# A change to a kernel

A Trainium2 kernel in raw Bass for eight cores. Each change is traced through the code before it is run; then its result is given, and at the end why.

## The inputs

From the reference program:

~~~python
kernel_name = 'mk_adaln_d1_jaxref_r8_c58ec4'
~~~

The reference program's inputs, by name, type and shape, before any split over the cores:

~~~text
L0_attn_x: float32 [8, 512, 128]
L0_attn_wq: float32 [1024, 128]
L0_attn_wk: float32 [1024, 128]
L0_attn_wv: float32 [1024, 128]
L0_attn_wo: float32 [128, 1024]
L0_ffn_g_shared: float32 [128]
L0_ffn_W1_s: float32 [2, 128, 512]
L0_ffn_b1_s: float32 [2, 512]
L0_ffn_W2_s: float32 [2, 512, 128]
L0_ffn_b2_s: float32 [2, 128]
L0_ffn_g_routed: float32 [128]
L0_ffn_W1_r: float32 [8, 128, 512]
L0_ffn_b1_r: float32 [8, 512]
L0_ffn_W2_r: float32 [8, 512, 128]
L0_ffn_b2_r: float32 [8, 128]
L0_ffn_centroids: float32 [128, 8]
L0_c: float32 [8, 128]
L0_wmod: float32 [128, 768]
~~~

## The kernel

This version passes the check below. Parts that the changes do not touch are left out, as marked.

~~~python
from contextlib import ExitStack
import concourse.bass as bass
from concourse import mybir
F32 = mybir.dt.float32
F32R = mybir.dt.float32r
ACT = mybir.ActivationFunctionType
ALU = mybir.AluOpType
AX = mybir.AxisListType
CORES = 8
P = 128
SEQ, C = 512, 128
CHUNKS, DH = 16, 64
PAIRS = CHUNKS // 2
GT = SEQ // CHUNKS
NPOS = GT * CHUNKS
GROUPS = SEQ // GT
QUADS, GQ = SEQ // P, P // GT
IT = NPOS // P
KQ = GQ * IT
TILES = QUADS * KQ
E_S, E_R, HID = 2, 8, 512
E = E_S + E_R
HT = HID // P
TOPK = 2
EPS_LN = 1e-5
EPS_RMS = float(2.0 ** -23)
EULER = 2.718281828459045
RING_S, RING_T, RING_P = 3, 2, 6
RING_H, RING_G, RING_Y, RING_W = 2, 4, 3, 2
EARLY = 6
T_LAG = 5
QK_AT, V_AT, Y_AT = (0, 4, 8, 12), (3, 7, 11, 15), (12, 13, 14, 15)
PV_AT = (12, 13, 13, 14, 16, 16, 17, 17)
O_AT = 18
TAIL, LAST_TAIL = 32, 77
LAST = 97
HALF_SEQ = SEQ // 2
E_HALVED = E_S + 1
UNITS = ([(e, h, t, HALF_SEQ) for t in (0, HALF_SEQ) for e in range(E_HALVED) for h in range(HT)]
         + [(e, h, 0, SEQ) for e in range(E_HALVED, E) for h in range(HT)])
NU, NA = len(UNITS), E_HALVED * HT
MOD_AT, MOD_STEP, SPLIT_AT, WARM = 3, 2, 14, 20
A_AT = (67, 74, 75) + tuple(range(77, 97))
ROUTE_STEP = 13
W2_LAG, SEL, Y_LAG, END = 4, -3, 5, 9
GATES_AT = NA + 9
SUMS = 1 + E_R
LOW = 32
def end_of(s):
    return NA + (E_S + s) * HT - 1
def sum_of(e):
    return max(0, e - E_S + 1)
def chain(eng, sem):
    seen = [0]
    def link(ins):
        seen[0] += 1
        ins.then_inc(sem, 1)
        eng.wait_ge(sem, seen[0])
    return link
def program(nc, dram):
    with ExitStack() as ctx:
        sem = lambda name: ctx.enter_context(nc.semaphore(name))
        sb = lambda name, shape, dt=F32: ctx.enter_context(nc.sbuf_tensor("t_" + name, shape, dt))
        psum = lambda name: ctx.enter_context(nc.psum_tensor(name, [P, 512], F32))
        ident, lower = sb("ident", [P, P]), sb("lower", [P, E_R, E_R])
        x, hT = sb("x", [P, QUADS, C]), sb("hT", [P, QUADS, P])
        mod = sb("mod", [P, 4, C])
        modT = sb("modT", [P, 3])
        unH, unL = sb("unH", [P, SEQ], F32R), sb("unL", [P, SEQ], F32R)
        wq, wk, wv, wo = (sb(name, [P, CHUNKS * DH]) for name in ("wq", "wk", "wv", "wo"))
# ... lines 71 to 76 left out
        wmod = raw[:].rearrange("p r k n -> p (r k n)")[:, 0:6 * C]
        stats, mv, rstd = sb("stats", [P, 6]), sb("mv", [P, QUADS, 2]), sb("rstd", [P, QUADS])
        sign, signT = sb("sign", [P, 2, C]), sb("signT", [P, 1])
        Q, KH, KL = (sb(name, [P, 2, GQ, NPOS], F32R) for name in ("Q", "KH", "KL"))
        V = sb("V", [P, 2, GQ, IT, DH])
        prob = sb("prob", [P, RING_P, NPOS])
        PT = sb("PT", [P, GQ, IT, NPOS])
        O = sb("O", [P, PAIRS, P])
# ... lines 85 to 87 left out
        euler, minus_half = sb("euler", [P, E_R]), sb("minus_half", [P, 1])
# ... lines 89 to 92 left out
        GH, GL = KH[:, 0], KL[:, 0]
        part, acc = PT[:, 1, 0:3, :], PT[:, 1, 3, :]
        w_late = {"w1H": Q[:, 0], "w1L": Q[:, 1], "w2H": KH[:, 1], "w2L": KL[:, 1]}
        def weights(name, e):
            return w_early[name][:, e, :] if e < EARLY else w_late[name][:, e - EARLY, :]
        bank_s = [psum("bank_s%d" % i) for i in range(RING_S)]
        bank_t = [psum("bank_t%d" % i) for i in range(RING_T)]
        bank_o, bank_qkv, bank_yu = psum("bank_o"), psum("bank_qkv"), psum("bank_yu")
        VW = IT * DH
        ps_y, ps_u = bank_yu[:, 0:C], bank_yu[:, C:2 * C]
        first_qk = (bank_qkv, bank_s[0], bank_s[1], bank_s[2])
        first_v = (bank_yu, bank_t[1], bank_t[0], bank_o)
        ps_mod, ps_modT, ps_z = bank_yu, bank_t[1][:, VW:VW + 3], (bank_o, bank_t[0], bank_t[0], bank_t[0])
        bank_h, bank_y = (bank_s[0], bank_s[1]), (bank_t[0], bank_t[1], bank_o)
        bank_g, bank_x, bank_back = (bank_qkv, bank_s[2]), bank_yu, (bank_yu, bank_s[0])
        c_loaded, small_loaded = sem("c_loaded"), sem("small_loaded")
        wmod_loaded = [sem("wmod_loaded%d" % i) for i in range(2)]
        x_loaded = [sem("x_loaded%d" % q) for q in range(QUADS)]
        wk_loaded = [sem("wk_loaded%d" % i) for i in range(2)]
        wq_loaded, wv_loaded, wo_loaded = sem("wq_loaded"), sem("wv_loaded"), sem("wo_loaded")
        expert_loaded = [sem("expert_loaded%d" % i) for i in range(RING_W)]
        const_ready, exp_c, silu_ready, modT_done, modT_ready, mod_done, mod_out, wq_ready, wo_ready = map(sem, (
            "const_ready", "exp_c", "silu_ready", "modT_done", "modT_ready", "mod_done", "mod_out", "wq_ready",
            "wo_ready"))
        mv_ready, rstd_ready, z_ready, zT_done, h_ready = map(sem, (
            "mv_ready", "rstd_ready", "z_ready", "zT_done", "h_ready"))
        qk_done, part_hi, part_lo, k_copied, v_done, v_ready = map(sem, (
            "qk_done", "part_hi", "part_lo", "k_copied", "v_done", "v_ready"))
        s_done, max_done, exp_done, rden_done, p_scaled, t_done, t_out, pv_done, o_dve, o_act, y_done = map(sem, (
            "s_done", "max_done", "exp_done", "rden_done", "p_scaled", "t_done", "t_out", "pv_done", "o_dve", "o_act",
            "y_done"))
        x_new, mv2_ready, rstd2_ready, u_ready, ms_ready, rr_ready, un_ready, x_out = map(sem, (
            "x_new", "mv2_ready", "rstd2_ready", "u_ready", "ms_ready", "rr_ready", "un_ready", "x_out"))
        unT_done, un_hi, un_lo, logit_done, logit_out, score_exp, cent_ready = map(sem, (
# ... lines 127 to 133 left out
        HALF = (slice(0, DH), slice(DH, P))
        def wait(eng, s, count):
            if count > 0:
                eng.wait_ge(s, count)
        def by_group(rows, bank):
            return bank[rows, :].rearrange("p (c g t) -> p c g t", c=4, g=GQ)
        def into_groups(buf, rows, par, half, odd):
            v = buf[rows, par, :, :].rearrange("p g (c o t) -> p o c g t", o=2, t=GT)
            return v[:, odd, 4 * half:4 * half + 4]
        def o_half(m, p, odd):
            slot = (2 * p + m) % GQ
            return (O[HALF[odd], :, slot * GT:(slot + 1) * GT],
                    bank_o[HALF[m], :].rearrange("p (c o t) -> p o c t", o=2, t=GT)[:, odd])
        def qk_bank(quad, f):
            return first_qk[f] if quad == 0 else bank_qkv
        def v_bank(quad, slot):
            return (first_v[slot] if quad == 0 else bank_qkv)[:, 0:VW]
        def tail_quad(k, offset):
            if k == LAST_TAIL + offset:
                return QUADS - 1
            q, r = divmod(k - TAIL - offset, KQ)
            return q if r == 0 and 0 <= q < QUADS - 1 else None
        def units_at(k):
            return [A_AT.index(k)] if k in A_AT else []
        def g_buffer(u):
            return prob[:, (TILES + u % RING_G) % RING_P, 0:UNITS[u][3]]
        LATE_UNITS = range(len(A_AT), NU + END)
        def pe_qk(pe, quad, f):
            w, half = (wk, wq)[f // 2], f % 2
            if quad == 0:
                pe.wait_ge(*((wk_loaded[f], 16) if f < 2 else (wq_ready, 1)))
            else:
                pe.wait_ge(v_ready, GQ * quad + f)
            pe.wait_ge(h_ready, quad + 1)
            for c in range(4):
                pair = 4 * half + c
                mm = pe.matmul(qk_bank(quad, f)[:, c * P:(c + 1) * P], w[:, pair * P:(pair + 1) * P], hT[:, quad, :],
                               start=True, stop=True)
            mm.then_inc(qk_done, 1)
        def pe_v(pe, quad, slot):
            if quad == 0 and slot == 0:
                pe.wait_ge(wv_loaded, 16)
            if quad == 0 and slot == 2:
                pe.wait_ge(h_ready, QUADS)
            if quad:
                pe.wait_ge(part_lo, 2 * (4 * quad + slot) + 2)
            rows = wv[:].rearrange("p (a c d) -> p c a d", c=4, d=DH)
            for c in range(4):
                mm = pe.matmul(v_bank(quad, slot)[c * GT:(c + 1) * GT, :], hT[:, quad, slot * GT:(slot + 1) * GT],
                               rows[:, c], start=True, stop=True, tile_position=(0, c * GT))
            mm.then_inc(v_done, 1)
        def pe_slot(pe, k):
            if k < TILES:
                quad, kq = divmod(k, KQ)
                par, slot, i = quad % 2, kq // IT, k % IT
                if kq == 0:
                    pe.wait_ge(part_lo, 8 * (quad + 1))
                    pe.wait_ge(k_copied, 64 * (quad + 1))
                wait(pe, exp_done, k - RING_S + 1)
                for part in (KH, KL):
                    mm = pe.matmul(bank_s[k % RING_S][:], Q[:, par, slot, i * P:(i + 1) * P], part[:, par, slot, :],
                                   start=(part is KH), stop=(part is KL))
                mm.then_inc(s_done, 1)
                if quad + 1 < QUADS and kq in V_AT:
                    pe_v(pe, quad + 1, V_AT.index(kq))
            kt = k - T_LAG
            if 0 <= kt < TILES:
                pe.wait_ge(p_scaled, kt + 1)
                wait(pe, t_out, kt - RING_T + 1)
                for a in range(IT):
                    mm = pe.transpose(bank_t[kt % RING_T][:, a * P:(a + 1) * P],
                                      prob[:, kt % RING_P, a * P:(a + 1) * P], ident[:])
                mm.then_inc(t_done, 1)
            for j, at in enumerate(PV_AT):
                p, r = divmod(k - at, 8)
                if r == 0 and 0 <= p < GROUPS // 2:
                    pe_pv(pe, p, j)
            quad, kq = divmod(k, KQ)
            if quad + 1 < QUADS and kq in QK_AT:
                pe_qk(pe, quad + 1, QK_AT.index(kq))
            quad, kq = k // KQ - 1, k % KQ
            if kq in Y_AT and 0 <= quad < QUADS:
                if kq == Y_AT[0]:
                    pe.wait_ge(o_dve, 4 * (quad + 1))
                    pe.wait_ge(o_act, 4 * (quad + 1))
                    wait(pe, logit_out, quad)
                    pe.wait_ge(wo_ready, 2)
                done = 2 * Y_AT.index(kq)
                for c in range(done, done + 2) if quad < QUADS - 1 else range(PAIRS) if done == 0 else ():
                    mm = pe.matmul(ps_y, O[:, c, :], wo[:, c * C:(c + 1) * C], start=(c == 0), stop=(c == PAIRS - 1),
                                   skip_group_check=True)
                if kq == Y_AT[-1 if quad < QUADS - 1 else 0]:
                    mm.then_inc(y_done, 1)
            quad = tail_quad(k, 6)
            if quad is not None:
                pe.wait_ge(un_ready, quad + 1)
                wait(pe, logit_out, quad)
                pe.transpose(ps_u, unq[:], ident[:]).then_inc(unT_done, 1)
            quad = tail_quad(k, 9)
            if quad is not None:
                if quad == 0:
                    pe.wait_ge(cent_ready, 1)
                pe.wait_ge(un_lo, quad + 1)
                cols = slice(quad * P, (quad + 1) * P)
                for n, (un, ce) in enumerate(((unH, centH), (unL, centH), (unH, centL))):
                    mm = pe.matmul(ps_u[:, 0:E_R], un[:, cols], ce[:], start=(n == 0), stop=(n == 2),
                                   skip_group_check=True)
                mm.then_inc(logit_done, 1)
            for u in units_at(k):
                pe_unit(pe, u)
# ... lines 244 to 258 left out
        def pe_unit(pe, u):
# ... lines 260 to 278 left out
            for s in range(1, SUMS):
                if u == end_of(s) - SEL:
# ... lines 281 to 283 left out
                    wait(pe, gate_out, s - 2)
                    pe.matmul(bank_g[s % 2][:], sel[:, s - 1, :], gT[:], start=True, stop=True).then_inc(gate_done, 1)
            v = u - W2_LAG
            if 0 <= v < NU:
# ... lines 288 to 301 left out
                for n_pass, (w, g) in enumerate((("w2H", GH), ("w2H", GL), ("w2L", GH))):
                    mm = pe.matmul(bank_y[s % RING_Y][:, t0:t0 + n], weights(w, e)[:, h * P:(h + 1) * P],
                                   g[:, v % RING_G, 0:n], start=bool(first and n_pass == 0),
                                   stop=bool(closes and n_pass == 2), skip_group_check=True)
                mm.then_inc(w2_done, 1)
        def back_at(q):
            return bank_back[q // 2][:, q % 2 * P:(q % 2 + 1) * P]
        def pe_back(pe):
# ... lines 310 to 317 left out
            for q in range(QUADS):
                mm = pe.matmul(back_at(q), last[:, q * P:(q + 1) * P], ident[:], start=False, stop=True,
                               is_transpose=True, skip_group_check=True)
                if q % 2:
                    mm.then_inc(back_done, 1)
        def act_qk(act, quad, f):
            for odd in range(2):
                act.wait_ge(qk_done, 4 * quad + f + 1)
                act.activation(into_groups((KH, Q)[f // 2], HALF[0], quad % 2, f % 2, odd),
                               by_group(HALF[odd], qk_bank(quad, f)), ACT.Copy).then_inc(part_hi, 1)
        def act_slot(act, k):
            if k < TILES:
                act.wait_ge(max_done, k + 1)
                wait(act, t_done, k - RING_P + 1)
                r = k % RING_P
                act.activation(prob[:, r, :], bank_s[k % RING_S][:], ACT.Exp, bias=nmax[:, r:r + 1],
                               accum_out=den[:, r:r + 1]).then_inc(exp_done, 1)
                quad, kq = divmod(k, KQ)
                if quad + 1 < QUADS and kq in QK_AT:
                    act_qk(act, quad + 1, QK_AT.index(kq))
            kt = k - T_LAG
            if 0 <= kt < TILES:
                g, i = divmod(kt, IT)
                act.wait_ge(t_done, kt + 1)
                if i == 0:
                    wait(act, pv_done, g // 2 - 1)
                act.activation(PT[:, g % GQ, :, i * P:(i + 1) * P],
                               bank_t[kt % RING_T][:].rearrange("p (a q) -> p a q", a=IT), ACT.Copy).then_inc(t_out, 1)
            p, r = divmod(k - O_AT, 8)
            if r == 0 and 0 <= p < GROUPS // 2:
                act.wait_ge(pv_done, p + 1)
                wait(act, y_done, p // 2)
                for odd in range(2):
                    o, sums = o_half(1, p, odd)
                    act.activation(o, sums, ACT.Copy).then_inc(o_act, 1)
            quad = tail_quad(k, 3)
            if quad is not None:
                act.wait_ge(u_ready, quad + 1)
                act.activation(sq[:], uq[:], ACT.Square, accum_out=ms[:]).then_inc(ms_ready, 1)
            quad = tail_quad(k, 7)
            if quad is not None:
                act.wait_ge(unT_done, quad + 1)
                act.activation(unH[:, quad * P:(quad + 1) * P], ps_u, ACT.Copy).then_inc(un_hi, 1)
            if k == TILES + 1:
                act.preload_act_table_set("gelu_and_others")
            for u in units_at(k):
                act_unit(act, u)
        def act_unit(act, u):
# ... lines 366 to 375 left out
            if 0 <= v < NU:
# ... lines 377 to 380 left out
                act.wait_ge(g_ready, v + 1)
                act.activation(GH[:, v % RING_G, 0:n], g_buffer(v), ACT.Copy).then_inc(g_hi, 1)
            if u == GATES_AT + 1:
                act.wait_ge(gT_done, 1)
                act.wait_ge(gT_zero, 1)
                act.activation(gT[0:E_R, :], bank_x[0:E_R, :], ACT.Copy).then_inc(gT_hi, 1)
        def dve_qk(dve, quad, f, odd):
            dve.wait_ge(part_hi, 2 * (4 * quad + f) + odd + 1)
            hi, lo = ((KH, KL), (Q, Q))[f // 2]
            dve.tensor_tensor(into_groups(lo, HALF[f // 2], quad % 2, f % 2, odd), by_group(HALF[odd], qk_bank(quad, f)),
                              into_groups(hi, HALF[0], quad % 2, f % 2, odd), ALU.subtract).then_inc(part_lo, 1)
        def dve_v(dve, quad, slot):
            dve.wait_ge(v_done, GQ * quad + slot + 1)
            wait(dve, pv_done, 2 * (quad - 2) + slot // 2 + 1)
            dve.tensor_copy(V[:, quad % 2, slot, :, :], v_bank(quad, slot).rearrange("p (a d) -> p a d", d=DH)
                            ).then_inc(v_ready, 1)
        def dve_slot(dve, link, k):
            if k < TILES:
                r = k % RING_P
                dve.wait_ge(s_done, k + 1)
                dve.tensor_reduce(nmax[:, r:r + 1], bank_s[k % RING_S][:], AX.X, ALU.max, negate=True
                                  ).then_inc(max_done, 1)
            if 1 <= k <= TILES:
                r = (k - 1) % RING_P
                dve.wait_ge(exp_done, k)
                dve.reciprocal(rden[:, r:r + 1], den[:, r:r + 1]).then_inc(rden_done, 1)
            quad, kq = divmod(k - 1, KQ)
            if 1 <= quad + 1 < QUADS and kq in QK_AT:
                for odd in range(2):
                    dve_qk(dve, quad + 1, QK_AT.index(kq), odd)
            quad, kq = divmod(k, KQ)
            if quad + 1 < QUADS and kq in V_AT:
                dve_v(dve, quad + 1, V_AT.index(kq))
            p, r = divmod(k - O_AT, 8)
            if r == 0 and 0 <= p < GROUPS // 2:
                dve.wait_ge(pv_done, p + 1)
                wait(dve, y_done, p // 2)
                for odd in range(2):
                    o, sums = o_half(0, p, odd)
                    dve.tensor_copy(o, sums).then_inc(o_dve, 1)
            dve_tail(dve, link, k)
            for u in units_at(k):
                dve_unit(dve, u)
        def dve_mod(dve, link, step):
            g, gc = mod[:, 0:4:3, :], modT[:, 2:3]
            if step == 0:
                dve.wait_ge(mod_out, 2)
                dve.tensor_scalar(sign[:], g, 0.0, 2.0, ALU.is_ge, ALU.mult)
                link(dve.tensor_scalar(signT[:], gc, 0.0, 2.0, ALU.is_ge, ALU.mult))
# ... lines 430 to 440 left out
            if step in (6, 7):
                if step == 6:
                    dve.wait_ge(wo_loaded, 16)
                w = wo[:].rearrange("p (a c) -> p a c", c=C)[:, (step - 6) * PAIRS // 2:(step - 5) * PAIRS // 2]
                dve.tensor_tensor(w, w, mod[:, 0, :].unsqueeze(1).to_broadcast([P, PAIRS // 2, C]), ALU.mult
                                  ).then_inc(wo_ready, 1)
        def dve_tail(dve, link, k):
            quad = tail_quad(k, 0)
            if quad is not None:
                dve.wait_ge(y_done, quad + 1)
                wait(dve, x_out, quad)
                dve.tensor_tensor(xq[:], ps_y, x[:, quad, :], ALU.add).then_inc(x_new, 1)
                dve.wait_ge(x_new, quad + 1)
                link(dve.bn_stats(stats[:], xq[:]))
# ... lines 455 to 545 left out
        def split_link(ins):
            pool_links[0](ins)
        def pool_slot(pool, k):
# ... lines 549 to 555 left out
            if quad is not None:
                pool.wait_ge(mv2_ready, quad + 1)
                pool_links[0](pool.tensor_scalar(rstd2[:], mv2[:, 1:2], EPS_LN, 1.0, ALU.add, ALU.mult))
                pool.tensor_tensor(rstd2[:], rstd2[:], minus_half[:], ALU.pow).then_inc(rstd2_ready, 1)
            quad = tail_quad(k, 4)
            if quad is not None:
                pool.wait_ge(ms_ready, quad + 1)
                pool_links[0](pool.tensor_scalar(rr[:], ms[:], C * EPS_RMS, 1.0, ALU.add, ALU.mult))
                pool.tensor_tensor(rr[:], rr[:], minus_half[:], ALU.pow).then_inc(rr_ready, 1)
                pool_links[0](pool.tensor_tensor(gu[:], uq[:], mod[:, 3, :], ALU.mult))
                pool.tensor_tensor(x[:, quad, :], xq[:], gu[:], ALU.add).then_inc(x_out, 1)
            quad = tail_quad(k, 11)
            if quad is not None:
                pool.wait_ge(logit_out, quad + 1)
                pool.tensor_tensor(score[:, quad, :], euler[:], neg_logit[:, quad, :], ALU.pow).then_inc(score_exp, 1)
            if k in SPLIT_SLOTS:
                split_step(pool, SPLIT_SLOTS.index(k))
        SPLIT_SLOTS = list(range(LAST))[SPLIT_AT::2][:5 * EARLY]
        def load_expert(eng, e):
            w1, w2, i = ("w1s", "w2s", e) if e < E_S else ("w1r", "w2r", e - E_S)
            done = expert_loaded[e % RING_W]
            eng.dma_start(raw[:, e % RING_W, 0, :], dram[w1][i]).then_inc(done, 16)
            eng.dma_start(raw[:, e % RING_W, 1, :].rearrange("p (h c) -> p h c", h=HT),
                          dram[w2][i].rearrange("(h p) c -> p h c", p=P)).then_inc(done, 16)
        def copy_keys(sp, quad):
            for half in range(2):
                for buf, ready in ((KH, part_hi), (KL, part_lo)):
                    sp.wait_ge(ready, 2 * (4 * quad + half) + 2)
                    cols = slice(8 * half * GT, 8 * (half + 1) * GT)
                    sp.dma_start(buf[HALF[1], quad % 2, :, cols].bitcast(F32),
                                 buf[HALF[0], quad % 2, :, cols].bitcast(F32)).then_inc(k_copied, 16)
        block = ctx.enter_context(nc.Block())
        @block.sync
        def _(sp):
            xr = dram["x"].rearrange("(q p) c -> p q c", p=P)
            sp.dma_start(x[:, 0, :], xr[:, 0, :]).then_inc(x_loaded[0], 16)
            sp.dma_start(wmod[:, 0:2 * C], dram["wmod"][:, 0:2 * C]).then_inc(wmod_loaded[0], 16)
            for i in range(2):
                cols = slice(i * 4 * P, (i + 1) * 4 * P)
                sp.dma_start(wk[:, cols], dram["wkT"][:, cols]).then_inc(wk_loaded[i], 16)
            sp.dma_start(wq[:], dram["wqT"]).then_inc(wq_loaded, 16)
            sp.dma_start(wv[:], dram["wvT"]).then_inc(wv_loaded, 16)
            sp.dma_start(wmod[:, 2 * C:], dram["wmod"][:, 2 * C:]).then_inc(wmod_loaded[1], 16)
            for name, t in (("cent", cent), ("g2", g2), ("b1", b1), ("b2T", b2T)):
                sp.dma_start(t[:], dram[name]).then_inc(small_loaded, 16)
            sp.dma_start(wo[:], dram["woT"]).then_inc(wo_loaded, 16)
            copy_keys(sp, 0)
            sp.wait_ge(mod_done, 2)
            for e in range(RING_W):
                load_expert(sp, e)
            nxt = RING_W
            for quad in range(1, QUADS):
                copy_keys(sp, quad)
                if quad == QUADS - 2:
                    sp.wait_ge(w_split, 2 * (nxt - RING_W + 1))
                    load_expert(sp, nxt)
                    nxt += 1
            for e in range(nxt, E):
                sp.wait_ge(w_split, 2 * (e - RING_W + 1))
                load_expert(sp, e)
            out = dram["out"].rearrange("(q p) c -> p q c", p=P)
            for i in range(2):
                half = slice(i * QUADS // 2, (i + 1) * QUADS // 2)
                sp.wait_ge(res_ready, i + 1)
                sp.dma_start(out[:, half, :], x[:, half, :]).then_inc(stored, 16)
            sp.wait_ge(stored, 32)
        @block.tensor
        def _(pe):
            pe.wait_ge(const_ready, 1)
            for i in range(WARM):
                pe.transpose(bank_s[0][:, 0:P], ident[:], ident[:])
            pe.wait_ge(wmod_loaded[0], 16)
            pe.wait_ge(z_ready, 1)
            pe.transpose(ps_z[0][:, 0:P], hT[:, 0, :], ident[:]).then_inc(zT_done, 1)
            pe.wait_ge(silu_ready, 1)
            for k in range(2):
                mm = pe.matmul(ps_modT[:, k:k + 1], wmod[:, k * C:(k + 1) * C], sc[:], start=True, stop=True)
            mm.then_inc(modT_done, 1)
            for f in range(4):
                pe_qk(pe, 0, f)
                if f == 1:
                    for q in range(1, QUADS):
                        pe.wait_ge(z_ready, q + 1)
                        mm = pe.transpose(ps_z[q][:, q * P:(q + 1) * P], hT[:, q, :], ident[:])
                    mm.then_inc(zT_done, 1)
            for slot in range(GQ):
                pe_v(pe, 0, slot)
            for k in range(LAST):
                pe_slot(pe, k)
                if k == MOD_AT:
                    pe.wait_ge(wmod_loaded[1], 16)
                    pe.wait_ge(silu_ready, 2)
                    pe.wait_ge(v_ready, 1)
                    pe.matmul(ps_mod[:], scB[:], wmod[:, 2 * C:6 * C], start=True, stop=True).then_inc(mod_done, 1)
                if k == MOD_AT + MOD_STEP:
                    pe.wait_ge(mod_out, 1)
                    pe.matmul(ps_mod[:, 0:1], wmod[:, 5 * C:6 * C], sc[:], start=True, stop=True).then_inc(mod_done, 1)
            for u in LATE_UNITS:
                pe_unit(pe, u)
            pe_back(pe)
        @block.scalar
        def _(act):
            act.preload_act_table_set("exp_and_others")
            act.dma_start(cT[:], dram["cT"]).then_inc(c_loaded, 16)
            xr = dram["x"].rearrange("(q p) c -> p q c", p=P)
            for q in range(1, QUADS):
                act.dma_start(x[:, q, :], xr[:, q, :]).then_inc(x_loaded[q], 16)
            act.wait_ge(c_loaded, 16)
            act.activation(ec[:], cT[:], ACT.Exp, scale=-1.0).then_inc(exp_c, 1)
            act.wait_ge(modT_ready, 1)
            for q in range(QUADS):
                act.wait_ge(zT_done, min(q, 1) + 1)
                act.activation(hT[:, q, :], ps_z[q][:, q * P:(q + 1) * P], ACT.Identity, scale=modT[:, 1:2],
                               bias=modT[:, 0:1]).then_inc(h_ready, 1)
                if q == 0:
                    for f in range(2):
                        act_qk(act, 0, f)
            for f in range(2, 4):
                act_qk(act, 0, f)
            for k in range(LAST):
                act_slot(act, k)
                if k == MOD_AT:
                    act.wait_ge(mod_done, 1)
                    act.activation(mod[:].rearrange("p k c -> p (k c)"), ps_mod[:], ACT.Copy).then_inc(mod_out, 1)
                if k == MOD_AT + MOD_STEP:
                    act.wait_ge(mod_done, 2)
                    act.activation(modT[:, 2:3], ps_mod[:, 0:1], ACT.Copy).then_inc(mod_out, 1)
            for u in LATE_UNITS:
                act_unit(act, u)
        @block.vector
        def _(dve):
            link = chain(dve, dve_chain)
            def statistics(q):
                dve.wait_ge(x_loaded[q], 16)
                wait(dve, mv_ready, q)
                link(dve.bn_stats(stats[:], x[:, q, :]))
                dve.bn_aggr(mv[:, q, :], stats[:]).then_inc(mv_ready, 1)
            def normalized(q):
                dve.wait_ge(mv_ready, q + 1)
                dve.wait_ge(rstd_ready, q + 1)
                dve.tensor_scalar(hT[:, q, :], x[:, q, :], mv[:, q, 0:1], rstd[:, q:q + 1], ALU.subtract, ALU.mult
                                  ).then_inc(z_ready, 1)
            statistics(0)
            dve.wait_ge(exp_c, 1)
            link(dve.tensor_scalar(ec[:], ec[:], 1.0, None, ALU.add))
            link(dve.reciprocal(ec[:], ec[:]))
            dve.tensor_tensor(sc[:], ec[:], cT[:], ALU.mult).then_inc(silu_ready, 1)
            normalized(0)
            dve.wait_ge(modT_done, 1)
            dve.tensor_copy(modT[:, 0:1], ps_modT[:, 0:1])
            dve.tensor_scalar(modT[:, 1:2], ps_modT[:, 1:2], 1.0, None, ALU.add).then_inc(modT_ready, 1)
            for q in range(1, QUADS):
                statistics(q)
            dve.wait_ge(silu_ready, 1)
            dve.tensor_copy(scB[:], sc[:].to_broadcast([P, P])).then_inc(silu_ready, 1)
            for q in range(1, QUADS):
                normalized(q)
            for f in range(4):
                for odd in range(2):
                    dve_qk(dve, 0, f, odd)
            for slot in range(GQ):
                dve_v(dve, 0, slot)
            for k in range(LAST):
                dve_slot(dve, link, k)
                if 0 <= k - MOD_AT - MOD_STEP - 1 < 8:
                    dve_mod(dve, link, k - MOD_AT - MOD_STEP - 1)
                if k == MOD_AT + 12:
                    dve.wait_ge(small_loaded, 64)
                    link(dve.tensor_copy(centH[:], cent[:]))
                    dve.tensor_tensor(centL[:], cent[:], centH[:], ALU.subtract).then_inc(cent_ready, 1)
                    dve.tensor_tensor(b2s[:], b2T[:, 0:1], b2T[:, 1:2], ALU.add)
                    dve.wait_ge(const_ready, 1)
                    dve.tensor_scalar(gT[:].rearrange("p (q c) -> p q c", q=QUADS),
                                      ident[:].unsqueeze(1).to_broadcast([P, QUADS, P]), 0.0, None, ALU.mult
                                      ).then_inc(gT_zero, 1)
                    dve.tensor_tensor(sel[:], ident[:, 0:E_R].unsqueeze(2).to_broadcast([P, E_R, P]),
                                      ident[:, LOW:LOW + E_R].unsqueeze(2).to_broadcast([P, E_R, P]), ALU.add
                                      ).then_inc(sel_ready, 1)
            for u in LATE_UNITS:
                dve_unit(dve, u)
            for i in range(2):
                half = slice(i * QUADS // 2, (i + 1) * QUADS // 2)
                dve.wait_ge(back_done, i + 1)
                dve.tensor_tensor(x[:, half, :], bank_back[i][:, 0:HALF_SEQ].rearrange(
                    "p (q c) -> p q c", c=C), x[:, half, :], ALU.add).then_inc(res_ready, 1)
        @block.gpsimd
        def _(pool):
            link = chain(pool, pool_chain)
            pool_links.append(link)
            link(pool.memset(ident[:], 0.0))
            pool.affine_select(out=ident[:], in_=ident[:], compare_op=ALU.not_equal, fill=1.0, base=0,
                               pattern=[[-1, P]], channel_multiplier=1).then_inc(const_ready, 1)
            link(pool.memset(minus_half[:], -0.5))
            for q in range(QUADS):
                pool.wait_ge(mv_ready, q + 1)
                link(pool.tensor_scalar(rstd[:, q:q + 1], mv[:, q, 1:2], EPS_LN, 1.0, ALU.add, ALU.mult))
                pool.tensor_tensor(rstd[:, q:q + 1], rstd[:, q:q + 1], minus_half[:], ALU.pow).then_inc(rstd_ready, 1)
            pool.wait_ge(wq_loaded, 16)
            pool.tensor_scalar(wq[:], wq[:], float(DH) ** -0.5, 1.0, ALU.mult, ALU.mult).then_inc(wq_ready, 1)
            link(pool.memset(lower[:], 1.0))
            pool.affine_select(out=lower[:], in_=lower[:], compare_op=ALU.is_gt, fill=0.0, base=0,
                               pattern=[[1, E_R], [-1, E_R]], channel_multiplier=0)
            pool.memset(euler[:], EULER)
            for k in range(LAST):
                pool_slot(pool, k)
            for i in range(5 * EARLY, 5 * E):
                split_step(pool, i)
            for s in range(1, SUMS - 1):
                pool.wait_ge(y_gated, s + 1)
                wait(pool, acc_done, s - 1)
                first = part[:, 0, :] if s == 1 else acc
                pool.tensor_tensor(acc, first, part[:, s % 3, :], ALU.add).then_inc(acc_done, 1)
def kernel(L0_attn_x, L0_attn_wq, L0_attn_wk, L0_attn_wv, L0_attn_wo, L0_ffn_g_shared, L0_ffn_W1_s, L0_ffn_b1_s,
           L0_ffn_W2_s, L0_ffn_b2_s, L0_ffn_g_routed, L0_ffn_W1_r, L0_ffn_b1_r, L0_ffn_W2_r, L0_ffn_b2_r,
# ... lines 770 to 788 left out
    dram = {k[:-5]: nc.dram_tensor(k, v.shape, F32, kind="ExternalInput").ap() for k, v in maps[0].items()}
    dram["out"] = nc.dram_tensor("out_dram", (SEQ, C), F32, kind="ExternalOutput").ap()
# ... lines 791 to 794 left out
~~~

## The check

Each version is built for the chip and then run in the instruction-level simulator with its race detector on. The run must end, and the outputs must be finite and agree with the reference within bounds. A version can fail by a data race, a semaphore race, a deadlock, NaN or inf, wrong values, a read of memory that it has not written, or a refusal by the build. The simulator fills memory that was never written with NaN and refuses most reads of bytes that still belong to an earlier tile. The race detector takes semaphore waits and drains, with what follows from them, as order. Queue order serves between TensorE's matmuls and transposes, except in the row-tile case below; on another engine it does not order a compute instruction's write after an earlier compute instruction's read, whatever the distance. It also counts as data races, when nothing orders them, two engines on one PSUM bank and 32-partition quadrant, reads included; two matmuls from different row tiles of one tiling mode into one bank and quadrant; and two Pool instructions in which different Q7 cores both read or both write the same 16 partitions, the cores being counted from each operand's start partition. A wait on an engine's compute instruction covers its earlier compute instructions. Most reads of SBUF or PSUM bytes last written under another tensor's name are refused, padding included.

## Change 1, to the kernel above

~~~diff
--- before.py
+++ after.py
@@ -23,6 +23,7 @@
 HT = HID // P
 TOPK = 2
 EPS_LN = 1e-5
+SCALE = float(DH) ** -0.5
 EPS_RMS = float(2.0 ** -23)
 EULER = 2.718281828459045
 RING_S, RING_T, RING_P = 3, 2, 6
@@ -30,6 +31,7 @@
 EARLY = 6
 T_LAG = 5
 QK_AT, V_AT, Y_AT = (0, 4, 8, 12), (3, 7, 11, 15), (12, 13, 14, 15)
+FIRST_V_AT = 1
 PV_AT = (12, 13, 13, 14, 16, 16, 17, 17)
 O_AT = 18
 TAIL, LAST_TAIL = 32, 77
@@ -100,24 +102,25 @@
         bank_o, bank_qkv, bank_yu = psum("bank_o"), psum("bank_qkv"), psum("bank_yu")
         VW = IT * DH
         ps_y, ps_u = bank_yu[:, 0:C], bank_yu[:, C:2 * C]
-        first_qk = (bank_qkv, bank_s[0], bank_s[1], bank_s[2])
-        first_v = (bank_yu, bank_t[1], bank_t[0], bank_o)
-        ps_mod, ps_modT, ps_z = bank_yu, bank_t[1][:, VW:VW + 3], (bank_o, bank_t[0], bank_t[0], bank_t[0])
+        first_k = (bank_s[0], bank_t[0], bank_t[1], bank_qkv)
+        first_q = (bank_yu, bank_s[2])
+        first_v = (bank_o[:, 0:VW], bank_o[:, VW:2 * VW], bank_t[1][:, 0:VW], bank_t[1][:, VW:2 * VW])
+        ps_mod, ps_modT, ps_z = bank_yu, bank_s[1][:, 0:2], bank_o
         bank_h, bank_y = (bank_s[0], bank_s[1]), (bank_t[0], bank_t[1], bank_o)
         bank_g, bank_x, bank_back = (bank_qkv, bank_s[2]), bank_yu, (bank_yu, bank_s[0])
         c_loaded, small_loaded = sem("c_loaded"), sem("small_loaded")
         wmod_loaded = [sem("wmod_loaded%d" % i) for i in range(2)]
-        x_loaded = [sem("x_loaded%d" % q) for q in range(QUADS)]
+        x_loaded = [sem("x_loaded%d" % i) for i in range(2)]
         wk_loaded = [sem("wk_loaded%d" % i) for i in range(2)]
-        wq_loaded, wv_loaded, wo_loaded = sem("wq_loaded"), sem("wv_loaded"), sem("wo_loaded")
+        wq_loaded = [sem("wq_loaded%d" % i) for i in range(2)]
+        wv_loaded, wo_loaded = sem("wv_loaded"), sem("wo_loaded")
         expert_loaded = [sem("expert_loaded%d" % i) for i in range(RING_W)]
-        const_ready, exp_c, silu_ready, modT_done, modT_ready, mod_done, mod_out, wq_ready, wo_ready = map(sem, (
-            "const_ready", "exp_c", "silu_ready", "modT_done", "modT_ready", "mod_done", "mod_out", "wq_ready",
-            "wo_ready"))
+        const_ready, exp_c, silu_ready, modT_done, modT_ready, mod_done, mod_out, wo_ready = map(sem, (
+            "const_ready", "exp_c", "silu_ready", "modT_done", "modT_ready", "mod_done", "mod_out", "wo_ready"))
         mv_ready, rstd_ready, z_ready, zT_done, h_ready = map(sem, (
             "mv_ready", "rstd_ready", "z_ready", "zT_done", "h_ready"))
-        qk_done, part_hi, part_lo, k_copied, v_done, v_ready = map(sem, (
-            "qk_done", "part_hi", "part_lo", "k_copied", "v_done", "v_ready"))
+        first_k_done, qk_done, part_hi, part_lo, k_copied, v_done, v_ready = map(sem, (
+            "first_k_done", "qk_done", "part_hi", "part_lo", "k_copied", "v_done", "v_ready"))
         s_done, max_done, exp_done, rden_done, p_scaled, t_done, t_out, pv_done, o_dve, o_act, y_done = map(sem, (
             "s_done", "max_done", "exp_done", "rden_done", "p_scaled", "t_done", "t_out", "pv_done", "o_dve", "o_act",
             "y_done"))
@@ -145,9 +148,9 @@
             return (O[HALF[odd], :, slot * GT:(slot + 1) * GT],
                     bank_o[HALF[m], :].rearrange("p (c o t) -> p o c t", o=2, t=GT)[:, odd])
         def qk_bank(quad, f):
-            return first_qk[f] if quad == 0 else bank_qkv
+            return first_q[f - 2] if quad == 0 else bank_qkv
         def v_bank(quad, slot):
-            return (first_v[slot] if quad == 0 else bank_qkv)[:, 0:VW]
+            return first_v[slot] if quad == 0 else bank_qkv[:, 0:VW]
         def tail_quad(k, offset):
             if k == LAST_TAIL + offset:
                 return QUADS - 1
@@ -158,11 +161,22 @@
         def g_buffer(u):
             return prob[:, (TILES + u % RING_G) % RING_P, 0:UNITS[u][3]]
         LATE_UNITS = range(len(A_AT), NU + END)
+        def pe_first_k(pe, n):
+            half, odd = divmod(n, 2)
+            if odd == 0:
+                pe.wait_ge(wk_loaded[half], 16)
+            pe.wait_ge(h_ready, 1)
+            for c in range(4):
+                chunk = 2 * (4 * half + c) + odd
+                for m in range(2):
+                    mm = pe.matmul(first_k[n][HALF[m], c * P:(c + 1) * P], wk[:, chunk * DH:(chunk + 1) * DH],
+                                   hT[:, 0, :], start=True, stop=True, tile_position=(0, m * DH))
+            mm.then_inc(first_k_done, 1)
         def pe_qk(pe, quad, f):
             w, half = (wk, wq)[f // 2], f % 2
             if quad == 0:
-                pe.wait_ge(*((wk_loaded[f], 16) if f < 2 else (wq_ready, 1)))
-            else:
+                pe.wait_ge(wq_loaded[half], 16)
+            elif quad > 1 or f:
                 pe.wait_ge(v_ready, GQ * quad + f)
             pe.wait_ge(h_ready, quad + 1)
             for c in range(4):
@@ -173,7 +187,6 @@
         def pe_v(pe, quad, slot):
             if quad == 0 and slot == 0:
                 pe.wait_ge(wv_loaded, 16)
-            if quad == 0 and slot == 2:
                 pe.wait_ge(h_ready, QUADS)
             if quad:
                 pe.wait_ge(part_lo, 2 * (4 * quad + slot) + 2)
@@ -186,14 +199,21 @@
             if k < TILES:
                 quad, kq = divmod(k, KQ)
                 par, slot, i = quad % 2, kq // IT, k % IT
-                if kq == 0:
+                if k == 0:
+                    pe.wait_ge(part_lo, 6)
+                if k == 2:
+                    pe.wait_ge(part_lo, 8)
+                if quad and kq == 0:
                     pe.wait_ge(part_lo, 8 * (quad + 1))
-                    pe.wait_ge(k_copied, 64 * (quad + 1))
+                    pe.wait_ge(k_copied, 64 * quad)
                 wait(pe, exp_done, k - RING_S + 1)
                 for part in (KH, KL):
                     mm = pe.matmul(bank_s[k % RING_S][:], Q[:, par, slot, i * P:(i + 1) * P], part[:, par, slot, :],
                                    start=(part is KH), stop=(part is KL))
                 mm.then_inc(s_done, 1)
+                if k == FIRST_V_AT:
+                    for v in range(GQ):
+                        pe_v(pe, 0, v)
                 if quad + 1 < QUADS and kq in V_AT:
                     pe_v(pe, quad + 1, V_AT.index(kq))
             kt = k - T_LAG
@@ -322,9 +342,14 @@
                     mm.then_inc(back_done, 1)
         def act_qk(act, quad, f):
             for odd in range(2):
-                act.wait_ge(qk_done, 4 * quad + f + 1)
+                act.wait_ge(qk_done, 4 * quad + f - 1)
                 act.activation(into_groups((KH, Q)[f // 2], HALF[0], quad % 2, f % 2, odd),
-                               by_group(HALF[odd], qk_bank(quad, f)), ACT.Copy).then_inc(part_hi, 1)
+                               by_group(HALF[odd], qk_bank(quad, f)), ACT.Copy, scale=(1.0, SCALE)[f // 2]
+                               ).then_inc(part_hi, 1)
+        def act_first_k(act, n):
+            act.wait_ge(first_k_done, n + 1)
+            act.activation(into_groups(KH, slice(0, P), 0, *divmod(n, 2)), by_group(slice(0, P), first_k[n]), ACT.Copy
+                           ).then_inc(part_hi, 1)
         def act_slot(act, k):
             if k < TILES:
                 act.wait_ge(max_done, k + 1)
@@ -387,8 +412,14 @@
         def dve_qk(dve, quad, f, odd):
             dve.wait_ge(part_hi, 2 * (4 * quad + f) + odd + 1)
             hi, lo = ((KH, KL), (Q, Q))[f // 2]
-            dve.tensor_tensor(into_groups(lo, HALF[f // 2], quad % 2, f % 2, odd), by_group(HALF[odd], qk_bank(quad, f)),
-                              into_groups(hi, HALF[0], quad % 2, f % 2, odd), ALU.subtract).then_inc(part_lo, 1)
+            dve.scalar_tensor_tensor(
+                out=into_groups(lo, HALF[f // 2], quad % 2, f % 2, odd), in0=by_group(HALF[odd], qk_bank(quad, f)),
+                scalar=(1.0, SCALE)[f // 2], in1=into_groups(hi, HALF[0], quad % 2, f % 2, odd), op0=ALU.mult,
+                op1=ALU.subtract).then_inc(part_lo, 1)
+        def dve_first_k(dve, n):
+            dve.wait_ge(part_hi, n + 1)
+            dve.tensor_tensor(into_groups(KL, slice(0, P), 0, *divmod(n, 2)), by_group(slice(0, P), first_k[n]),
+                              into_groups(KH, slice(0, P), 0, *divmod(n, 2)), ALU.subtract).then_inc(part_lo, 1)
         def dve_v(dve, quad, slot):
             dve.wait_ge(v_done, GQ * quad + slot + 1)
             wait(dve, pv_done, 2 * (quad - 2) + slot // 2 + 1)
@@ -409,6 +440,9 @@
                 for odd in range(2):
                     dve_qk(dve, quad + 1, QK_AT.index(kq), odd)
             quad, kq = divmod(k, KQ)
+            if k == FIRST_V_AT:
+                for v in range(GQ):
+                    dve_v(dve, 0, v)
             if quad + 1 < QUADS and kq in V_AT:
                 dve_v(dve, quad + 1, V_AT.index(kq))
             p, r = divmod(k - O_AT, 8)
@@ -589,17 +623,18 @@
         def _(sp):
             xr = dram["x"].rearrange("(q p) c -> p q c", p=P)
             sp.dma_start(x[:, 0, :], xr[:, 0, :]).then_inc(x_loaded[0], 16)
-            sp.dma_start(wmod[:, 0:2 * C], dram["wmod"][:, 0:2 * C]).then_inc(wmod_loaded[0], 16)
             for i in range(2):
                 cols = slice(i * 4 * P, (i + 1) * 4 * P)
                 sp.dma_start(wk[:, cols], dram["wkT"][:, cols]).then_inc(wk_loaded[i], 16)
-            sp.dma_start(wq[:], dram["wqT"]).then_inc(wq_loaded, 16)
+            sp.dma_start(x[:, 1:QUADS, :], xr[:, 1:QUADS, :]).then_inc(x_loaded[1], 16)
+            for i in range(2):
+                cols = slice(i * 4 * P, (i + 1) * 4 * P)
+                sp.dma_start(wq[:, cols], dram["wqT"][:, cols]).then_inc(wq_loaded[i], 16)
             sp.dma_start(wv[:], dram["wvT"]).then_inc(wv_loaded, 16)
             sp.dma_start(wmod[:, 2 * C:], dram["wmod"][:, 2 * C:]).then_inc(wmod_loaded[1], 16)
             for name, t in (("cent", cent), ("g2", g2), ("b1", b1), ("b2T", b2T)):
                 sp.dma_start(t[:], dram[name]).then_inc(small_loaded, 16)
             sp.dma_start(wo[:], dram["woT"]).then_inc(wo_loaded, 16)
-            copy_keys(sp, 0)
             sp.wait_ge(mod_done, 2)
             for e in range(RING_W):
                 load_expert(sp, e)
@@ -626,20 +661,19 @@
                 pe.transpose(bank_s[0][:, 0:P], ident[:], ident[:])
             pe.wait_ge(wmod_loaded[0], 16)
             pe.wait_ge(z_ready, 1)
-            pe.transpose(ps_z[0][:, 0:P], hT[:, 0, :], ident[:]).then_inc(zT_done, 1)
+            pe.transpose(ps_z[:, 0:P], hT[:, 0, :], ident[:]).then_inc(zT_done, 1)
             pe.wait_ge(silu_ready, 1)
             for k in range(2):
                 mm = pe.matmul(ps_modT[:, k:k + 1], wmod[:, k * C:(k + 1) * C], sc[:], start=True, stop=True)
             mm.then_inc(modT_done, 1)
-            for f in range(4):
+            for n in range(4):
+                pe_first_k(pe, n)
+            for f in range(2, 4):
                 pe_qk(pe, 0, f)
-                if f == 1:
-                    for q in range(1, QUADS):
-                        pe.wait_ge(z_ready, q + 1)
-                        mm = pe.transpose(ps_z[q][:, q * P:(q + 1) * P], hT[:, q, :], ident[:])
-                    mm.then_inc(zT_done, 1)
-            for slot in range(GQ):
-                pe_v(pe, 0, slot)
+            pe.wait_ge(z_ready, QUADS)
+            for q in range(1, QUADS):
+                mm = pe.transpose(ps_z[:, q * P:(q + 1) * P], hT[:, q, :], ident[:])
+            mm.then_inc(zT_done, 1)
             for k in range(LAST):
                 pe_slot(pe, k)
                 if k == MOD_AT:
@@ -657,21 +691,19 @@
         def _(act):
             act.preload_act_table_set("exp_and_others")
             act.dma_start(cT[:], dram["cT"]).then_inc(c_loaded, 16)
-            xr = dram["x"].rearrange("(q p) c -> p q c", p=P)
-            for q in range(1, QUADS):
-                act.dma_start(x[:, q, :], xr[:, q, :]).then_inc(x_loaded[q], 16)
+            act.dma_start(wmod[:, 0:2 * C], dram["wmod"][:, 0:2 * C]).then_inc(wmod_loaded[0], 16)
             act.wait_ge(c_loaded, 16)
             act.activation(ec[:], cT[:], ACT.Exp, scale=-1.0).then_inc(exp_c, 1)
             act.wait_ge(modT_ready, 1)
             for q in range(QUADS):
                 act.wait_ge(zT_done, min(q, 1) + 1)
-                act.activation(hT[:, q, :], ps_z[q][:, q * P:(q + 1) * P], ACT.Identity, scale=modT[:, 1:2],
+                act.activation(hT[:, q, :], ps_z[:, q * P:(q + 1) * P], ACT.Identity, scale=modT[:, 1:2],
                                bias=modT[:, 0:1]).then_inc(h_ready, 1)
                 if q == 0:
-                    for f in range(2):
-                        act_qk(act, 0, f)
-            for f in range(2, 4):
-                act_qk(act, 0, f)
+                    for n in range(4):
+                        act_first_k(act, n)
+                    act_qk(act, 0, 2)
+            act_qk(act, 0, 3)
             for k in range(LAST):
                 act_slot(act, k)
                 if k == MOD_AT:
@@ -686,21 +718,18 @@
         def _(dve):
             link = chain(dve, dve_chain)
             def statistics(q):
-                dve.wait_ge(x_loaded[q], 16)
+                dve.wait_ge(x_loaded[min(q, 1)], 16)
                 wait(dve, mv_ready, q)
                 link(dve.bn_stats(stats[:], x[:, q, :]))
                 dve.bn_aggr(mv[:, q, :], stats[:]).then_inc(mv_ready, 1)
-            def normalized(q):
-                dve.wait_ge(mv_ready, q + 1)
-                dve.wait_ge(rstd_ready, q + 1)
-                dve.tensor_scalar(hT[:, q, :], x[:, q, :], mv[:, q, 0:1], rstd[:, q:q + 1], ALU.subtract, ALU.mult
-                                  ).then_inc(z_ready, 1)
             statistics(0)
             dve.wait_ge(exp_c, 1)
             link(dve.tensor_scalar(ec[:], ec[:], 1.0, None, ALU.add))
             link(dve.reciprocal(ec[:], ec[:]))
             dve.tensor_tensor(sc[:], ec[:], cT[:], ALU.mult).then_inc(silu_ready, 1)
-            normalized(0)
+            dve.wait_ge(rstd_ready, 1)
+            dve.tensor_scalar(hT[:, 0, :], x[:, 0, :], mv[:, 0, 0:1], rstd[:, 0:1], ALU.subtract, ALU.mult
+                              ).then_inc(z_ready, 1)
             dve.wait_ge(modT_done, 1)
             dve.tensor_copy(modT[:, 0:1], ps_modT[:, 0:1])
             dve.tensor_scalar(modT[:, 1:2], ps_modT[:, 1:2], 1.0, None, ALU.add).then_inc(modT_ready, 1)
@@ -708,13 +737,11 @@
                 statistics(q)
             dve.wait_ge(silu_ready, 1)
             dve.tensor_copy(scB[:], sc[:].to_broadcast([P, P])).then_inc(silu_ready, 1)
-            for q in range(1, QUADS):
-                normalized(q)
-            for f in range(4):
+            for n in range(4):
+                dve_first_k(dve, n)
+            for f in range(2, 4):
                 for odd in range(2):
                     dve_qk(dve, 0, f, odd)
-            for slot in range(GQ):
-                dve_v(dve, 0, slot)
             for k in range(LAST):
                 dve_slot(dve, link, k)
                 if 0 <= k - MOD_AT - MOD_STEP - 1 < 8:
@@ -746,12 +773,15 @@
             pool.affine_select(out=ident[:], in_=ident[:], compare_op=ALU.not_equal, fill=1.0, base=0,
                                pattern=[[-1, P]], channel_multiplier=1).then_inc(const_ready, 1)
             link(pool.memset(minus_half[:], -0.5))
-            for q in range(QUADS):
-                pool.wait_ge(mv_ready, q + 1)
-                link(pool.tensor_scalar(rstd[:, q:q + 1], mv[:, q, 1:2], EPS_LN, 1.0, ALU.add, ALU.mult))
-                pool.tensor_tensor(rstd[:, q:q + 1], rstd[:, q:q + 1], minus_half[:], ALU.pow).then_inc(rstd_ready, 1)
-            pool.wait_ge(wq_loaded, 16)
-            pool.tensor_scalar(wq[:], wq[:], float(DH) ** -0.5, 1.0, ALU.mult, ALU.mult).then_inc(wq_ready, 1)
+            for first, last in ((0, 1), (1, QUADS)):
+                pool.wait_ge(mv_ready, last)
+                link(pool.tensor_scalar(rstd[:, first:last], mv[:, first:last, 1], EPS_LN, 1.0, ALU.add, ALU.mult))
+                pool.tensor_tensor(rstd[:, first:last], rstd[:, first:last],
+                                   minus_half[:].to_broadcast([P, last - first]), ALU.pow).then_inc(rstd_ready, 1)
+            pool.wait_ge(rstd_ready, 2)
+            for q in range(1, QUADS):
+                pool.tensor_scalar(hT[:, q, :], x[:, q, :], mv[:, q, 0:1], rstd[:, q:q + 1], ALU.subtract, ALU.mult
+                                   ).then_inc(z_ready, 1)
             link(pool.memset(lower[:], 1.0))
             pool.affine_select(out=lower[:], in_=lower[:], compare_op=ALU.is_gt, fill=0.0, base=0,
                                pattern=[[1, E_R], [-1, E_R]], channel_multiplier=0)
~~~

### Trace

1. The diff, in order.
- Constants: `SCALE` = 0.125 and `FIRST_V_AT = 1`.
- PSUM: `first_k` = s0, t0, t1, qkv. `first_q` = yu, s2. `first_v` = two halves of `bank_o` and two halves of `bank_t[1]`. `ps_modT` goes to s1, and `ps_z` is `bank_o` alone.
- Semaphores: `x_loaded` and `wq_loaded` become two each, `first_k_done` is new, and `wq_ready` is gone.
- PE: `pe_first_k` is new; `pe_qk` has new waits; `pe_v` waits `h_ready` 4 at slot 0. `pe_slot` waits `part_lo` 6 then 8, `k_copied` becomes 64*quad, and the quad-0 V work runs at k=1.
- ACT: `act_qk` counts shift by -2 and gain a scale; `act_first_k` is new.
- DVE: `dve_qk` becomes `scalar_tensor_tensor`; `dve_first_k` is new; quad-0 `dve_v` runs at k=1.
- SP and ACT DMAs are regrouped, and `copy_keys(sp, 0)` is removed.
- Pool: rstd in two batches, hT[1..3] normalized, wq scaling removed.

2. `first_k` values. For n=0, chunk = 2c, and output rows HALF[0] and HALF[1] both get wk[:, chunk].T @ hT[:, 0]. The old path put chunk 2*pair+odd in HALF[odd], then copied the top half of KH to the bottom by DMA. `divmod(n, 2)` = (half, odd) fills the last two arguments of `into_groups`. Both halves of KH and KL in quad 0 are therefore written by ACT and DVE on partitions 0-127. The removed copy is replaced by value.

3. `part_hi` and `part_lo` counts. ACT increments `part_hi` 4 times for n=0..3, then to 5,6 for f=2 and 7,8 for f=3. `dve_qk(0,2,odd)` waits 4+odd+1 = 5,6, and f=3 waits 7,8. `part_lo` follows in the same way. Quad 1, f=0 waits 9,10 as before.

4. Does k=0 start too early at `part_lo` 6? Q columns 0..255 come from half 0 (c 0..3, o, t). Slots k=0,1 read i=0,1, which are columns 0..255. k=2 reads 256..383 and waits 8. All K parts are covered by 4. Nothing is read early.

5. `qk_done`: PE increments to 1,2 for quad 0 (f=2,3) and to 3 for (1,0). ACT waits 4*quad+f-1 = 1, 2, 3. For (3,3) it waits 14, which equals 2+12. `k_copied` 64*quad at quad 1 is 64, from four DMAs of 16. Both counts agree.

6. Bank reuse before the slots.
- s1: DVE reads `ps_modT` before incrementing `modT_ready`, ACT raises `h_ready` after that, and PE waits `h_ready` 1 before k=1 writes s1.
- `bank_o`: q=0 is read by ACT before `h_ready` 1, which `pe_first_k` waits on before the q=1..3 transposes. `pe_v(0,0)` waits `h_ready` 4, so all ACT reads of `ps_z` are over.
- qkv: `pe_qk(1,0)` has no `v_ready` wait, but PE waited `part_lo` 6 at k=0, past the fourth `dve_first_k`.
- s2 is covered by `part_lo` 8, and yu for `ps_mod` at k=3 likewise.

7. `z_ready` now has two incrementing engines. Pool's three follow `mv_ready` 4, which DVE reaches only after its own `z_ready` increment. DVE gets there through `modT_done`, which PE gives after its wait for 1. The wait for 1 cannot be met by Pool. `rstd_ready` goes 1 then 2, the second also behind `mv_ready` 4. No semaphore race shows here.

8. Pool reads x[1..3] without waiting `x_loaded[1]`, but DVE waited it before `mv_ready` 2..4. The operands mv[:, 1:4, 1], rstd[:, 1:4] and the broadcast minus_half are all [P, 3] in SBUF. ACT overwrites hT[1..3] only after `zT_done` 2, behind PE's reads.

9. Deadlock? PE at k=0 waits `h_ready` 2 inside `pe_qk(1,0)`. ACT gives it after `zT_done` 2, issued before the slots. DVE at k=1 waits `s_done` 2, `exp_done` 1, `part_hi` 10, then `v_done` 1. PE passes all of these without needing DVE beyond `part_lo` 8. At k=4 `pe_qk(1,1)` waits `v_ready` 5: four from quad 0, one from the V step at k=3. No cycle.

10. `scalar_tensor_tensor` with a PSUM in0 and an SBUF in1 has only one PSUM tensor, and the factor 0.125 is exact. Its operands have three free dims: c, g, t. The Trainium skill's page on DVE scalar operands and state says the three 3-D pattern layout of `tensor_tensor` holds no immediate. It does not state the layout of this instruction, so refusal stays a possibility only.

11. Quad-0 V at k=1. PE runs `for v in range(GQ): pe_v(pe, 0, v)`. Inside, `if quad == 0 and slot == 0` gives the only waits, for `wv_loaded` and `h_ready`; `if quad:` is skipped. Four groups of four matmuls are thus issued with no wait on DVE:
- v=0 writes `bank_o[:, 0:256]`, `v_done` 1
- v=1 writes `bank_o[:, 256:512]`, `v_done` 2
- v=2 writes `bank_t[1][:, 0:256]`, `v_done` 3
- v=3 writes `bank_t[1][:, 256:512]`, `v_done` 4.

The output slice `[c * GT:(c + 1) * GT, :]` puts c=0..3 on partitions 0, 32, 64 and 96, so every quadrant is written.

12. Can DVE read one half while PE writes the other? `dve_v(0,0)` waits `v_done` GQ*0+0+1 = 1, and `pv_done` 2*(0-2)+0+1 = -3 is no wait. It then reads `bank_o[:, 0:256]` on all partitions. PE's v=1 matmuls write `bank_o` columns 256:512 after the increment to 1, and nothing makes them wait for `v_ready` 1.

13. Does an earlier DVE wait delay the read past v=1? DVE's waits at k=1 before it are `s_done` 2 (PE's S matmul, before the V work), `exp_done` 1, and `part_hi` 9 and 10 (from `qk_done` 3, at k=0). None comes after PE's v=1. The pair is unordered. The same pair exists in `bank_t[1]`: `dve_v(0,2)` waits `v_done` 3 while PE writes v=3.

14. Disjoint columns do not help. The Trainium skill's PSUM page says a TensorE write and a VectorE read of one bank and quadrant collide whatever the addresses, and asks for guarding by bank. The old `first_v` had four different banks, so one count per slot sufficed there.

15. Remaining places. `PT`, `bank_t[1]` at kt=1 (k=6) and `bank_o` for PV come later. `pe_pv` is not printed, so its waits are not judged.

16. The certain finding is the bank conflict in `bank_o` at k=1, between `pe_v(0,1)` and `dve_v(0,0)`, then again in `bank_t[1]`. A refusal of the immediate-bearing instruction would come earlier, but no stated rule establishes it. The forecast is a data race report on a PSUM bank.

Verdict before the run: it fails with a data race (chance of passing: 6 in 100).

### Result

The version was refused by the build.

~~~text
AssertionError: scalar_tensor_tensor: in1 lowers to [[4096, 64], [64, 4], [512, 4], [1, 32]], which has 3 free dimensions of more than one element; the compiler back end takes at most two besides the partition dimension (contiguous dimensions merge: slice or rearrange the operand so that they do, or issue one scalar_tensor_tensor per outer index) (the compiler back end: "ScalarTensorTensor instruction requires 2D or 3D inputs")
  line 821, in kernel: program(nc, dram)
  line 717, in program: @block.vector
  line 744, in _: dve_qk(dve, 0, f, odd)
  line 415, in dve_qk: dve.scalar_tensor_tensor(
~~~

## Trying a fix

The message refuses `in1` of the `scalar_tensor_tensor` in `dve_qk(dve, 0, f, odd)`. After the partition pair [4096, 64] come c [64, 4], g [512, 4] and t [1, 32]: three free dimensions, none of which merge, where two are allowed. `into_groups` made the same view for the old `tensor_tensor`; change 1's new instruction set the refusal off. Q still needs SCALE inside the subtraction, because `wq` is no longer scaled. One instruction per g leaves c and t, and `part_lo` must rise only on the last. K needs no factor and can return to `tensor_tensor`. This is the only printed use of that instruction. Steps 12 to 14 also hold: `dve_v(0, 0)` must wait `v_done` 2, and slot 2 must wait 4, so that PE has left the shared bank.

~~~diff
--- before.py
+++ after.py
@@ -413,8 +413,14 @@
             dve.wait_ge(part_hi, 2 * (4 * quad + f) + odd + 1)
             hi, lo = ((KH, KL), (Q, Q))[f // 2]
-            dve.scalar_tensor_tensor(
-                out=into_groups(lo, HALF[f // 2], quad % 2, f % 2, odd), in0=by_group(HALF[odd], qk_bank(quad, f)),
-                scalar=(1.0, SCALE)[f // 2], in1=into_groups(hi, HALF[0], quad % 2, f % 2, odd), op0=ALU.mult,
-                op1=ALU.subtract).then_inc(part_lo, 1)
+            low = into_groups(lo, HALF[f // 2], quad % 2, f % 2, odd)
+            full = by_group(HALF[odd], qk_bank(quad, f))
+            high = into_groups(hi, HALF[0], quad % 2, f % 2, odd)
+            if f < 2:
+                ins = dve.tensor_tensor(low, full, high, ALU.subtract)
+            else:
+                for g in range(GQ):
+                    ins = dve.scalar_tensor_tensor(out=low[:, :, g, :], in0=full[:, :, g, :], scalar=SCALE,
+                                                   in1=high[:, :, g, :], op0=ALU.mult, op1=ALU.subtract)
+            ins.then_inc(part_lo, 1)
         def dve_first_k(dve, n):
             dve.wait_ge(part_hi, n + 1)
@@ -422,5 +428,5 @@
                               into_groups(KH, slice(0, P), 0, *divmod(n, 2)), ALU.subtract).then_inc(part_lo, 1)
         def dve_v(dve, quad, slot):
-            dve.wait_ge(v_done, GQ * quad + slot + 1)
+            dve.wait_ge(v_done, GQ * quad + (slot if quad else slot | 1) + 1)
             wait(dve, pv_done, 2 * (quad - 2) + slot // 2 + 1)
             dve.tensor_copy(V[:, quad % 2, slot, :, :], v_bank(quad, slot).rearrange("p (a d) -> p a d", d=DH)
~~~

Each Q subtraction now has c and t as its only free dimensions, and the four write disjoint columns; `part_lo` keeps its counts because a wait on the last covers the earlier three. For quad 0, `v_done` 2 and 4 put both writes of a shared bank before its reads, and PE waits for no `dve_v` before issuing them, so no cycle arises. The remaining risk is another fault hidden behind the build refusal, most likely touching unprinted lines. Chance of passing: 80 in 100.

The patched version passed the check.

The run confirms that the per-`g` form builds and that the whole patched version passes, though it was not run on a chip. The patch cures the refusal and keeps `SCALE` in the subtraction, at the price of four Q instructions in place of one. The `v_done` hunk was not tested alone, so no run proves it needed; it gives up the overlap of a quad-0 V read with PE's write to the other half of that bank.

## Why change 1 failed

The rule comes from the message: a `scalar_tensor_tensor` input may have at most two free dimensions of more than one element after merging. Before change 1, `dve_qk` was protected by using `tensor_tensor` on the same view, which the builder accepts with three. The second fault, which no run showed, has its rule in the check: two engines on one PSUM bank and quadrant need order, whatever the columns. Four separate banks in the old `first_v` gave that protection.

On a chip. The build refuses this version, so no program exists and nothing reaches a chip.

The trace in hindsight. Step 10 reached the right instruction, counted "three free dims: c, g, t", and then closed with "refusal stays a possibility only". Step 16 ranked it below the bank conflict because "no stated rule establishes it". A build refusal precedes any race, so its likelihood had to be weighed first. The swap from an instruction that had carried this view to one that also takes a scalar made the operand form the new risk. The limit of two itself is printed only in the message. Step 10 was also loose on `in0`, which `by_group` makes from 512 contiguous columns and which merges to one free dimension.

Steps 11 to 14 describe a second fault, which the refusal kept from being run. The patched version does not have it: `(slot if quad else slot | 1) + 1` gives 2, 2, 4, 4 for quad 0, so both halves of a bank are written before either is read.

To carry over. When a change replaces `tensor_tensor` by `scalar_tensor_tensor` on strided views, write out each operand's steps and counts, merge what is contiguous, and compare the free dimensions left with the new instruction's limit of two before looking for races.
